# Three-layer graph network followed by a top-two mixture-of-experts block

A Trainium2 kernel in raw Bass, and a series of changes to it. Each change is traced through the code, then its result is given.

Node rows are handled in `NT` tiles of 128 and edges in `ET` tiles; three graph layers run first, then a final loop applies a router, eight experts and a residual addition to each tile. Every engine has its own instruction stream, and semaphores, many of them counted per buffer slot, order the traffic between them. The tensor engine makes many of the products from high, low and cross parts in PSUM; the scalar engine makes high parts, rescales partial sums and applies exponentials and gated ReLUs; the vector engine makes the remaining parts, the statistics and the selection. GPSIMD does indirect gathers and scatters and the gate arithmetic, while the sync engine loads and stores rows. Many late-stage tensors are placed at fixed offsets over buffers that earlier stages have finished with.

## The inputs

The reference program's inputs, by name, type and shape:

~~~text
x: float32 [10000, 512]
src: int32 [20000]
dst: int32 [20000]
L0_gnn_Wl0: float32 [512, 512]
L0_gnn_bl0: float32 [512]
L0_gnn_Wr0: float32 [512, 512]
L0_gnn_a0: float32 [512]
L0_gnn_Wl1: float32 [512, 512]
L0_gnn_bl1: float32 [512]
L0_gnn_Wr1: float32 [512, 512]
L0_gnn_a1: float32 [512]
L0_gnn_Wl2: float32 [512, 512]
L0_gnn_bl2: float32 [512]
L0_gnn_Wr2: float32 [512, 512]
L0_gnn_a2: float32 [512]
L0_ffn_Wr: float32 [512, 8]
L0_ffn_br: float32 [8]
L0_ffn_W1: float32 [8, 512, 64]
L0_ffn_b1: float32 [8, 64]
L0_ffn_W2: float32 [8, 64, 512]
L0_ffn_b2: float32 [8, 512]
~~~

## The kernel

This version passes the check below. Parts that the changes do not touch are left out, as marked.

~~~python
from contextlib import ExitStack
import concourse.bass as bass
from concourse import mybir
ALU = mybir.AluOpType
ACT = mybir.ActivationFunctionType
AX = mybir.AxisListType
F32 = mybir.dt.float32
F32R = mybir.dt.float32r
BF16 = mybir.dt.bfloat16
I32 = mybir.dt.int32
U32 = mybir.dt.uint32
P = 128
EPS = 1e-5
FAR = 1 << 22
STEP = 2.0 ** 12
UNDER = 1.0 - 2.0 ** -13
FIRST, LATE = 3, 9
RING = 8
AWAY = 26
def at(i, c, ring):
    return i * ring + c, c % ring, i + c // ring
def build(nc, x, src, dst, Wl, bl, Wr, al, Wg, bg, W1, b1, W2, b2, out):
    N, D = x.shape
    E = src.shape[0]
    X = W1.shape[0]
    F = W1.shape[2]
    C = D // P
    LAYERS = len(Wl)
    NT = -(-N // P)
    ET = -(-E // P)
    ER = E - (ET - 1) * P
    NR = N - (NT - 1) * P
    PAIRS = NT // 2
    assert D == 512 and X * F == 512 and X == 8 and NT == 2 * PAIRS + 1 and ET == 4 * PAIRS + 1
    EB = ET - P
    ZERO = ET * P
    BLOCKS = [(0, P), (1, EB)]
    def uses(slot):
        return PAIRS + (slot == 0)
    y_d = nc.dram_tensor("y_rows", (NT * P, D), F32, kind="Internal").ap()
    s_d = nc.dram_tensor("sum_rows", (ET * P + 1, D), F32, kind="Internal").ap()
    z_d = nc.dram_tensor("z_rows", (AWAY * P, D), F32, kind="Internal").ap()
    b2_d = nc.dram_tensor("b2_rows", (4 * X, D), F32, kind="Internal").ap()
    with ExitStack() as ctx:
        def sb(name, shape, dt=F32):
            return ctx.enter_context(nc.sbuf_tensor(name, shape, dt))
        def pb(name, shape, dt=F32):
            return ctx.enter_context(nc.psum_tensor(name, shape, dt))
        def sem(name):
            return ctx.enter_context(nc.semaphore(name))
        def sems(name, n):
            return [sem(f"{name}{k}") for k in range(n)]
# ... lines 53 to 80 left out
        LG, EX, TOP, CW, HIGH, LOW = (X * k for k in (0, 1, 2, 3, 4, 6))
        STAT, MEAN, VAR, RSTD, SHIFT, LOWEST, SUM, INV, IDX, TOPW = 0, 6, 7, 8, 9, 10, 11, 12, 13, 15
        op = sb("op", [P, 2, 8])
        LO, HI, DST, START, HEAD, BEGUN, NEXT, PREV = range(8)
# ... lines 85 to 100 left out
        down_high = nc.alloc_sbuf_tensor_at("down_high", [P, C, D], F32R, offset=res_at + 56 * D)
        down_low = nc.alloc_sbuf_tensor_at("down_low", [P, C, D], F32R, offset=res_at + 72 * D)
        down_cross = nc.alloc_sbuf_tensor_at("down_cross", [P, C, D], F32R, offset=res_at + 88 * D)
        h_high = nc.alloc_sbuf_tensor_at("h_high", [P, D], F32R, offset=wz_at)
        h_low = nc.alloc_sbuf_tensor_at("h_low", [P, D], F32R, offset=wz_at + 4 * D)
        h_cross = nc.alloc_sbuf_tensor_at("h_cross", [P, D], F32R, offset=wz_at + 8 * D)
        xhs = nc.alloc_sbuf_tensor_at("xhs", [P, 2, D], F32R, offset=wy_at)
        xls = nc.alloc_sbuf_tensor_at("xls", [P, 2, D], F32R, offset=wy_at + 8 * D)
        xcs = nc.alloc_sbuf_tensor_at("xcs", [P, 2, D], F32R, offset=hw_at)
        b2s = nc.alloc_sbuf_tensor_at("b2s", [P, D], F32R, offset=hw_at + 8 * D)
        avec = nc.alloc_sbuf_tensor_at("avec", [P, D], F32, offset=hw_at + 12 * D)
        wy = nc.alloc_sbuf_tensor_at("wy", [P, C, D], F32, offset=wy_at)
        w_high = nc.alloc_sbuf_tensor_at("w_high", [P, C, D], F32R, offset=wy_at)
        w_low = nc.alloc_sbuf_tensor_at("w_low", [P, C, D], F32R, offset=wz_at)
# ... lines 115 to 129 left out
        def tmp(k, n=P):
            return res[:, NT - 8 + k // 4, (k % 4) * P:(k % 4) * P + n]
# ... lines 132 to 139 left out
        def int_rows(name, b):
            return tmp(ints[name][b]).bitcast(I32)
        def flt_rows(name, b):
            return tmp(flts[name][b])
# ... lines 144 to 148 left out
        def psZ(l, s):
            return (psY[s] if l == 0 else (psH, psM)[s])[:, :]
# ... lines 151 to 232 left out
        down_ps = sem("down_ps")
        down_wide = sem("down_wide")
        top_set = sem("top_set")
        gchain = sem("gchain")
        cw_made = sem("cw_made")
        pad_set = sem("pad_set")
        block = ctx.enter_context(nc.Block())
        def all_turns(eng, signals, rounds, step=1):
            for slot, s in enumerate(signals):
                eng.wait_ge(s, rounds * uses(slot) * step)
        def turns(eng, n, fresh):
            if fresh:
                yield 0
            with eng.Fori(1 if fresh else 0, n) as i:
                yield i
        def each_pair(eng, step, fresh):
            for i in turns(eng, PAIRS, fresh):
                for c in range(2):
                    step(i, c)
            step(PAIRS, 0)
        def span(eng, first, last):
            if eng is nc.tensor:
                yield from range(first, last)
            else:
                with eng.Fori(first, last) as i:
                    yield i
        def each_split(eng, step):
            for c in range(2):
                step(0, c)
            for i in span(eng, 1, PAIRS - 1):
                for c in range(2):
                    step(i, c)
            for t in range(NT - 3, NT):
                step(t // 2, t % 2)
        def each_four(eng, step, fresh):
            for i in turns(eng, PAIRS, fresh):
                for c in range(4):
# ... lines 270 to 283 left out
        START_SLOT = (1, 0)
        MEND_SLOT = (2, 3)
# ... lines 286 to 291 left out
        def rows_of(t, n=P):
            return slice(t * P, t * P + n) if isinstance(t, int) else bass.ds(t * P, n)
        def kept(t, n=P):
            return res[0:n, t, :] if isinstance(t, int) else res[0:n, bass.ds(t, 1), :].rearrange("p a d -> p (a d)")
# ... lines 296 to 301 left out
        def node_of(k):
            return k + AWAY if k < NT - AWAY else k - (NT - AWAY)
        def place(k):
            return k + AWAY if k < NT - AWAY else k - (NT - AWAY) + AWAY
# ... lines 306 to 311 left out
        def _(sp):
# ... lines 313 to 316 left out
            def store_y(i, c, k):
                t, s, n = at(i, c, 2)
                sp.wait_ge(y_sb[s], k * uses(s) + n + 1)
                sp.dma_start(y_d[rows_of(t)], outs[:, s, :]).then_inc(y_st[s], 16)
# ... lines 321 to 342 left out
            def load_own(k):
                t, s, n = node_of(k), k % 2, k // 2
                sp.wait_ge(var_in[s], uses(s) + n)
                r = NR if t == NT - 1 else P
                sp.dma_start(outs[0:r, s, :], x[rows_of(t, r)]).then_inc(xe_in[s], 16)
            def make_room():
                for a in range(0, AWAY, 2):
# ... lines 350 to 378 left out
                    sp.wait_ge(mend_st, 32 * LAYERS)
                    for k in range(4):
                        load_own(k)
                all_turns(sp, z_sb, l + 1)
                if l + 1 < LAYERS:
                    each_pair(sp, lambda i, c: store_y(i, c, l + 1), True)
            def store_out(k):
                t, s, n = node_of(k), k % 2, k // 2
                r = NR if t == NT - 1 else P
                sp.wait_ge(o_sb[s], n + 1)
                sp.dma_start(out[rows_of(t, r)], kept(place(k), r)).then_inc(o_st[s], 16)
            def bring_back(j):
                for s in range(2):
                    sp.wait_ge(o_st[s], 16 * (j + 1))
                a = 2 * j
                sp.dma_start(res[:, AWAY + a:AWAY + a + 2, :], z_d[a * P:(a + 2) * P].rearrange("(t p) d -> p t d", p=P))\
                  .then_inc(z_back, 16)
            for k in range(4, NT):
                load_own(k)
                if k >= 6:
                    store_out(k - 6)
                j = k - AWAY - 4
                if 0 <= j < AWAY // 2:
                    bring_back(j)
            for k in range(NT - 6, NT):
                store_out(k)
            all_turns(sp, o_st, 1, 16)
            sp.wait_ge(zero_st, 16)
        @block.gpsimd
        def _(pool):
            pool.memset(int_rows("src", 1), 0).then_inc(ids_pad, 1)
            pool.memset(int_rows("dst", 1), -1).then_inc(ids_pad, 1)
            load_x(pool, 0, 0, rows, xn_ready, 0, x_in)
            load_x(pool, 0, 1, rows, xn_ready, 0, x_in)
            pool.iota(iota[:, :], pattern=[[1, P]], base=0, channel_multiplier=0,
                      allow_small_or_imprecise_dtypes=True).then_inc(const_set, 1)
            pool.memset(ident[:, :], 0.0).then_inc(const_set, 1)
            pool.memset(hTs0[:, 0:2 * P], 1.0).then_inc(const_set, 1)
            pool.memset(hTs0[:, 2 * P:3 * P], 0.0).then_inc(const_set, 1)
# ... lines 418 to 424 left out
            for b, r in BLOCKS:
                pool.iota(op[:, b, START:START + 1], pattern=[[0, 1]], base=b * P * P, channel_multiplier=P,
                          allow_small_or_imprecise_dtypes=True).then_inc(const_set, 1)
            pool.iota(group, pattern=[[0, 1]], base=0, channel_multiplier=1).then_inc(const_set, 1)
            pool.memset(half, -0.5).then_inc(const_set, 1)
            pool.wait_ge(const_set, 11)
            def rstd(i, c, k):
                t, s, n = at(i, c, 2)
                pool.wait_ge(var_in[s], k * uses(s) + n + 1)
                pool.tensor_tensor(st[:, s, RSTD:RSTD + 1], st[:, s, VAR:VAR + 1], half, ALU.pow)\
                    .then_inc(rstd_in[s], 1)
# ... lines 436 to 456 left out
            for l in range(LAYERS):
# ... lines 458 to 476 left out
                for b, r in BLOCKS:
                    pool.wait_ge(mend_add, 2 * l + b + 1)
                    pool.indirect_dma_start(out=s_d, out_offset=bass.IndirectOffsetOnAxis(
                                                ap=ixf[0:r, 2 + b:3 + b], axis=0),
                                            in_=rows[0:r, MEND_SLOT[b], :], in_offset=None,
                                            bounds_check=ZERO, oob_is_err=False).then_inc(mend_st, 16)
                if l + 1 == LAYERS:
                    pool.memset(cwT[:, :, :].bitcast(F32), 0.0).then_inc(pad_set, 1)
# ... lines 485 to 489 left out
            def gather_own(k, read, rounds):
                s, n = k % 2, k // 2
                pool.wait_ge(read[s], rounds * uses(s) + n)
                pool.indirect_dma_start(out=rows[:, s, :], out_offset=None, in_=s_d,
                                        in_offset=bass.IndirectOffsetOnAxis(ap=col(nodeI, node_of(k)), axis=0),
                                        bounds_check=ZERO).then_inc(node_in[s], 16)
            def scale_shift(k):
                s, n = k % 2, k // 2
                rstd(n, s, 1)
                pool.wait_ge(rstd_in[s], uses(s) + n + 1)
                pool.tensor_scalar(st[:, s, SHIFT:SHIFT + 1], st[:, s, MEAN:MEAN + 1], st[:, s, RSTD:RSTD + 1], -1.0,
                                   ALU.mult, ALU.mult).then_inc(shift_in[s], 1)
            def gates(k):
                s, n = k % 2, k // 2
                def gate(a):
                    return sm[:, s, a:a + X]
                pool.wait_ge(top_set, k + 1)
                for a, j in ((LG, 0), (EX, 1)):
                    pool.tensor_scalar(gate(a), iota[:, 0:X], st[:, s, IDX + j:IDX + j + 1], st[:, s, TOPW + j:TOPW + j + 1],
                                       ALU.is_equal, ALU.mult).then_inc(gchain, 1)
                pool.wait_ge(hg_sb[s], n)
                pool.wait_ge(cw_set[s], n)
                pool.wait_ge(gchain, 2 * (k + 1))
                pool.tensor_tensor(gate(CW), gate(LG), gate(EX), ALU.add).then_inc(cw_made, 1)
            gather_own(0, xn_ready, LAYERS)
            gather_own(1, xn_ready, LAYERS)
            scale_shift(0)
            gather_own(2, var_in, 1)
            scale_shift(1)
            gather_own(3, var_in, 1)
            for k in range(NT):
                gates(k)
                if k + 2 < NT:
                    scale_shift(k + 2)
                if k + 4 < NT:
                    gather_own(k + 4, var_in, 1)
        @block.tensor
        def _(pe):
            def transposes(dest, tile, signal=None):
                for c in range(C):
                    mm = pe.transpose(dest[:, c * P:(c + 1) * P], tile[:, c * P:(c + 1) * P], ident[:, :])
                if signal is not None:
                    mm.then_inc(signal, 1)
            def turn_lists():
                pe.wait_ge(rows_set, 1)
                for b, r in BLOCKS:
                    for k, name in enumerate(("src", "lo", "hi", "head")):
                        mm = pe.transpose(psS[b][:, k * P:k * P + r], flt_rows(name, b)[0:r, :], ident[0:r, 0:r])
                    mm.then_inc(lists_ps, 1)
            def x_transpose(i, c, k):
                t, s, n = at(i, c, 2)
                pe.wait_ge(xn_ready[s], k * uses(s) + n + 1)
                pe.wait_ge(xT_kept[s], k * uses(s) + n)
                transposes(psT[s], rows[:, 2 + s, :], xT_ps[s])
            def kept_product(dest, t, w, signal):
                for c in range(C):
                    mm = pe.matmul(dest, part(t, c), w[:, c, :], start=(c == 0), stop=(c == C - 1))
                mm.then_inc(signal, 1)
            def y_product(i, c, k):
                t, s, n = at(i, c, 2)
                pe.wait_ge(xT_kept[s], k * uses(s) + n + 1)
                pe.wait_ge(y_sb[s], k * uses(s) + n)
                kept_product(psY[s][:, :], t, wy, y_ps[s])
            def y_high(i, c, k):
# ... lines 554 to 556 left out
                for q in range(C):
                    mm = pe.matmul(psY[s][:, :], x_high[:, q * P:(q + 1) * P], w_high[:, q, :],
                                   start=(q == 0), stop=False, skip_group_check=True)
                mm.then_inc(hh_ps, 1)
            def y_low(i, c, k):
                t, s, n = at(i, c, 2)
                pe.wait_ge(xl_set, (k - 1) * NT + t + 1)
                for q in range(C):
                    mm = pe.matmul(psY[s][:, :], x_low[:, q * P:(q + 1) * P], w_low[:, q, :],
                                   start=False, stop=(q == C - 1), skip_group_check=True)
                mm.then_inc(ll_ps, 1)
            def y_cross(i, c, k):
                t, s, n = at(i, c, 2)
                pe.wait_ge(xd_set[s], (k - 1) * uses(s) + n + 1)
                pe.wait_ge(wide[s], (k - 1) * uses(s) + n + 1)
                for q in range(C):
                    mm = pe.matmul(psY[s][:, :], x_cross[:, s, q * P:(q + 1) * P], w_cross[:, q, :],
                                   start=False, stop=(q == C - 1), skip_group_check=True)
                mm.then_inc(y_ps[s], 1)
            def count(i, c, start=False):
                t, g, n = at(i, c, 4)
                pe.wait_ge(oh_set[g], 2 * (n + 1))
                pe.matmul(psH[:, 0:NT], onehot[:, g, 0:P], onehot[:, g, P:P + NT], start=start, stop=True,
                          skip_group_check=True).then_inc(oh_used[g], 1)
            def first_dense():
                x_transpose(0, 0, 0)
                turn_lists()
                pe.wait_ge(wy_in, 16)
                y_product(0, 0, 0)
                count(0, 0, True)
                count(0, 1)
                count(0, 2)
                x_transpose(0, 1, 0)
                y_product(0, 1, 0)
                x_transpose(0, 2, 0)
                count(0, 3)
                count(0, 4)
                for i in range(1, PAIRS):
                    for c in range(2):
                        x_transpose(i, c + 1, 0)
                        y_product(i, c, 0)
                        count(i, 2 * c + 1)
                        count(i, 2 * c + 2)
                y_product(PAIRS, 0, 0)
            def dense(k):
                pe.wait_ge(high_parts, k)
                x_transpose(0, 2, k)
                if k == 1:
                    pe.wait_ge(z_sb[0], uses(0))
                def tile(i, c):
# ... lines 607 to 619 left out
            def plan_counts():
# ... lines 621 to 624 left out
                for b, r in BLOCKS:
                    mm = pe.transpose(psH[:, (1 + b) * P:(1 + b) * P + r], openlo[b][0:r, :], ident[0:r, 0:r])
                mm.then_inc(plan_ps, 1)
            def plan_heads():
                pe.wait_ge(plan_rp, 1)
                for b, r in BLOCKS:
                    mm = pe.matmul(psS[b][0:r, 0:NT], openlo[b][:, 0:r], starts, start=True, stop=True)
                mm.then_inc(plan_hf, 1)
            def z_product(i, c, l):
                t, s, n = at(i, c, 2)
# ... lines 635 to 662 left out
            for l in range(LAYERS):
# ... lines 664 to 692 left out
                for b, r in BLOCKS:
                    for kb, kr in BLOCKS[b:]:
                        pe.wait_ge(mend_in[kb], 16 * (l + 1))
                        mm = pe.matmul(psS[b][0:r, :], mendM[0:kr, kb, b * P:b * P + r],
                                       rows[0:kr, START_SLOT[kb], :], start=(kb == b), stop=(kb == 1))
                    mm.then_inc(mend_ps, 1)
                for node in late[2:-2]:
                    z_product(*node, l)
# ... lines 701 to 703 left out
                for node in late[-2:]:
                    z_product(*node, l)
            def x_turn(k):
                s, n = k % 2, k // 2
                pe.wait_ge(xn_ready[s], LAYERS * uses(s) + n + 1)
                pe.wait_ge(xd_set[s], (LAYERS - 1) * uses(s) + n)
                transposes(psT[s], rows[:, 2 + s, :], xT_ps[s])
            def router(k):
                s, n = k % 2, k // 2
                pe.wait_ge(xh_set, (LAYERS - 1) * NT + k + 1)
                pe.wait_ge(xl_set, (LAYERS - 1) * NT + k + 1)
                if k > 0:
                    pe.wait_ge(lg_sb[1 - s], (k - 1) // 2 + 1)
                for q in range(C):
                    pe.matmul(psM[:, 0:2 * X], xhs[:, s, q * P:(q + 1) * P], wg2[:, q, :], start=(q == 0), stop=False)
                for q in range(C):
                    mm = pe.matmul(psM[:, 0:2 * X], xls[:, s, q * P:(q + 1) * P], wg2[:, q, :], start=False,
                                   stop=(q == C - 1))
                mm.then_inc(lg_ps[s], 1)
            def up_parts(k):
                s, n = k % 2, k // 2
                pe.wait_ge(hg_sb[s], n)
                for q in range(C):
                    pe.matmul(psY[s][:, :], xhs[:, s, q * P:(q + 1) * P], up_high[:, q, :],
                              start=(q == 0), stop=False, skip_group_check=True)
                for q in range(C):
                    mm = pe.matmul(psY[s][:, :], xls[:, s, q * P:(q + 1) * P], up_low[:, q, :],
                                   start=False, stop=(q == C - 1), skip_group_check=True)
                mm.then_inc(ll_ps, 1)
            def up_across(k):
                s, n = k % 2, k // 2
                pe.wait_ge(xd_set[s], (LAYERS - 1) * uses(s) + n + 1)
                pe.wait_ge(wide[s], (LAYERS - 1) * uses(s) + n + 1)
                for q in range(C):
                    mm = pe.matmul(psY[s][:, :], xcs[:, s, q * P:(q + 1) * P], up_cross[:, q, :],
                                   start=False, stop=False, skip_group_check=True)
                pe.matmul(psY[s][:, :], twos[:, :], b1s[:, :], start=False, stop=True, skip_group_check=True)\
                  .then_inc(y_ps[s], 1)
            def hidden_turn(k):
                s, n = k % 2, k // 2
                pe.wait_ge(hg_sb[s], n + 1)
                if k > 0:
                    pe.wait_ge(hid_cross, k)
                    pe.wait_ge(cw_sb[1 - s], (k - 1) // 2 + 1)
                transposes(psS[0], outs[:, 2 + s, :], hT_ps[s])
                pe.wait_ge(cw_set[s], n + 1)
                pe.transpose(psS[1][0:4 * X, 0:P], sm[:, s, HIGH:HIGH + 4 * X], ident[:, :])\
                  .then_inc(cw_ps[s], 1)
            def down_parts(k):
                s, n = k % 2, k // 2
                if k > 0:
                    pe.wait_ge(o_sb[1 - s], (k - 1) // 2 + 1)
                pe.wait_ge(hid_high, k + 1)
                for q in range(C):
                    pe.matmul(psH[:, :], h_high[:, q * P:(q + 1) * P], down_high[:, q, :],
                              start=(q == 0), stop=False, skip_group_check=True)
                pe.wait_ge(hid_low, k + 1)
                for q in range(C):
                    mm = pe.matmul(psH[:, :], h_low[:, q * P:(q + 1) * P], down_low[:, q, :],
                                   start=False, stop=(q == C - 1), skip_group_check=True)
                mm.then_inc(down_ps, 1)
            def down_across(k):
                s, n = k % 2, k // 2
# ... lines 767 to 770 left out
                              start=False, stop=False, skip_group_check=True)
                pe.wait_ge(cw_sb[s], n + 1)
                pe.matmul(psH[:, :], cwT[:, s, :], b2s[:, :], start=False, stop=True, skip_group_check=True)\
                  .then_inc(o_ps[s], 1)
            x_turn(0)
            all_turns(pe, z_sb, LAYERS)
            pe.wait_ge(ex_set, 2 * C + 3)
            for k in range(NT):
                router(k)
                up_parts(k)
                if k + 1 < NT:
                    x_turn(k + 1)
                if k == 2:
                    pe.wait_ge(b2_back, 16)
                if k >= 2:
                    down_parts(k - 2)
                up_across(k)
                if k >= 1:
                    hidden_turn(k - 1)
                if k >= 2:
                    down_across(k - 2)
            down_parts(NT - 2)
            hidden_turn(NT - 1)
# ... lines 794 to 797 left out
        def _(act):
            def copy(o, i_, signal):
                act.activation(o, i_, ACT.Copy).then_inc(signal, 1)
            def keep_xT(i, c, k):
                t, s, n = at(i, c, 2)
                act.wait_ge(xT_ps[s], k * uses(s) + n + 1)
                if k == 0:
                    copy(kept(t), psT[s][:, :], xT_kept[s])
                    return
                act.activation(psS[s][:, :], psT[s][:, :], ACT.Relu, scale=-1.0).then_inc(neg_ps[s], 1)
                act.wait_ge(neg_ps[s], (k - 1) * uses(s) + n + 1)
                for q in range(C):
# ... lines 810 to 812 left out
            def widen(i, c, k):
                t, s, n = at(i, c, 2)
                act.wait_ge(ll_ps, (k - 1) * NT + t + 1)
                act.activation(psY[s][:, :], psY[s][:, :], ACT.Copy, scale=1.0 + 1.0 / STEP).then_inc(wide[s], 1)
            def take_y(i, c, k):
                t, s, n = at(i, c, 2)
# ... lines 819 to 834 left out
                all_turns(act, xd_set, l)
                act.dma_start(bvec[:, :], bl[l].partition_broadcast(P)).then_inc(bvec_in, 16)
            def store_sums(i, c, l):
                t, g, n = at(i, c, 4)
                act.wait_ge(seg_sb[g], l * uses(g) + n + 1)
                act.dma_start(s_d[rows_of(t)], outs[:, g, :]).then_inc(seg_st[g], 16)
            act.wait_ge(acol_set, 1)
            for l in range(LAYERS):
                if l > 0:
                    for g in range(4):
                        act.wait_ge(seg_st[g], 16 * l * uses(g))
                    act.wait_ge(mend_add, 2 * l)
                keep_xT(0, 0, l)
                if l == 0:
                    for i in turns(act, PAIRS, True):
                        for c in range(2):
# ... lines 851 to 881 left out
                        store_sums(*e, l)
            def x_top(k):
                s, n = k % 2, k // 2
                act.wait_ge(xT_ps[s], LAYERS * uses(s) + n + 1)
                act.wait_ge(y_ps[s], LAYERS * uses(s) + n)
                act.activation(xhs[:, s, :], psT[s][:, :], ACT.Copy, scale=UNDER).then_inc(xh_set, 1)
            def exps(k):
                s, n = k % 2, k // 2
                act.wait_ge(lg_sb[s], n + 1)
                act.activation(sm[:, s, EX:EX + X], sm[:, s, LG:LG + X], ACT.Exp, scale=-1.0,
                               bias=st[:, s, LOWEST:LOWEST + 1], accum_out=st[:, s, SUM:SUM + 1])\
                   .then_inc(p_sb[s], 1)
            def up_wide(k):
                s, n = k % 2, k // 2
                act.wait_ge(ll_ps, (LAYERS - 1) * NT + k + 1)
                act.activation(psY[s][:, :], psY[s][:, :], ACT.Copy, scale=1.0 + 1.0 / STEP).then_inc(wide[s], 1)
            def gated(k):
                s, n = k % 2, k // 2
                act.wait_ge(y_ps[s], LAYERS * uses(s) + n + 1)
                act.wait_ge(cw_made, k + 1)
                act.wait_ge(hT_ps[s], n)
                for e in range(X):
                    cols = slice(e * F, (e + 1) * F)
                    g_ = act.activation(outs[:, 2 + s, cols], psY[s][:, cols], ACT.Relu,
                                        scale=sm[:, s, CW + e:CW + e + 1])
                g_.then_inc(hg_sb[s], 1)
            def norm(k):
                s, n = k % 2, k // 2
                act.wait_ge(shift_in[s], n + 1)
                act.activation(rows[:, 2 + s, :], kept(place(k)), ACT.Identity, scale=st[:, s, RSTD:RSTD + 1],
                               bias=st[:, s, SHIFT:SHIFT + 1]).then_inc(xn_ready[s], 1)
            def h_top(k):
                s, n = k % 2, k // 2
                act.wait_ge(down_ps, k)
                act.wait_ge(hT_ps[s], n + 1)
                act.activation(h_high[:, :], psS[0][:, :], ACT.Copy, scale=UNDER).then_inc(hid_high, 1)
                act.wait_ge(o_ps[s], n)
                act.wait_ge(cw_ps[s], n + 1)
                copy(cwT[0:4 * X, s, :], psS[1][0:4 * X, 0:P], cw_sb[s])
            def widen_down(k):
                act.wait_ge(down_ps, k + 1)
                act.activation(psH[:, :], psH[:, :], ACT.Copy, scale=1.0 + 1.0 / STEP).then_inc(down_wide, 1)
            act.wait_ge(mend_add, 2 * LAYERS)
            act.wait_ge(pad_set, 2)
            norm(0)
            x_top(0)
            for k in range(NT):
                if k >= 2:
                    h_top(k - 2)
                if k + 1 < NT:
                    norm(k + 1)
                if k >= 1:
                    gated(k - 1)
                exps(k)
                up_wide(k)
                if k + 1 < NT:
                    x_top(k + 1)
                if k >= 2:
                    widen_down(k - 2)
            h_top(NT - 2)
            gated(NT - 1)
            widen_down(NT - 2)
            h_top(NT - 1)
            widen_down(NT - 1)
        @block.vector
        def _(dve):
            done = [0]
            def link(ins):
                done[0] += 1
                ins.then_inc(vchain, 1)
                dve.wait_ge(vchain, done[0])
            def linker(tile, per):
                k = [0]
# ... lines 955 to 960 left out
                return one
            def copy(o, i_):
                return dve.tensor_copy(o, i_)
            def split_dst():
                dve.wait_ge(ids_in, 96)
                for b, r in BLOCKS:
                    dve.tensor_scalar(int_rows("lo", b)[0:r], int_rows("dst", b)[0:r], P - 1, None,
                                      ALU.bitwise_and).then_inc(vchain, 1)
                    dve.tensor_scalar(int_rows("hi", b)[0:r], int_rows("dst", b)[0:r], 7, None,
                                      ALU.arith_shift_right).then_inc(vchain, 1)
                    dve.tensor_copy(flt_rows("dst", b)[0:r], int_rows("dst", b)[0:r]).then_inc(vchain, 1)
                    dve.tensor_copy(flt_rows("src", b)[0:r], int_rows("src", b)[0:r]).then_inc(vchain, 1)
                done[0] += 8
                dve.wait_ge(vchain, done[0])
            def set_heads():
                dve.wait_ge(const_set, 10)
                for b, r in BLOCKS:
                    val, dstf = flt_rows("val", b), flt_rows("dst", b)
                    dve.tensor_copy(flt_rows("lo", b)[0:r], int_rows("lo", b)[0:r]).then_inc(vchain, 1)
                    dve.tensor_copy(flt_rows("hi", b)[0:r], int_rows("hi", b)[0:r]).then_inc(vchain, 1)
                    dve.memset(val[0:r, 0:1], 0.0).then_inc(vchain, 1)
                    dve.tensor_copy(op[0:r, b, DST:DST + 1], dstf[0:r, 0:1]).then_inc(vchain, 1)
                    dve.tensor_tensor(val[0:r, 1:P], dstf[0:r, 1:P], dstf[0:r, 0:P - 1], ALU.not_equal)\
                       .then_inc(vchain, 1)
                done[0] += 10
                dve.wait_ge(vchain, done[0])
                for b, r in BLOCKS:
                    val = flt_rows("val", b)
                    dve.tensor_copy(op[0:r, b, LO:LO + 1], flt_rows("lo", b)[0:r, 0:1]).then_inc(vchain, 1)
                    dve.tensor_copy(op[0:r, b, HI:HI + 1], flt_rows("hi", b)[0:r, 0:1]).then_inc(vchain, 1)
                    dve.tensor_tensor(val[0:r, 1:P], val[0:r, 1:P], iota[0:r, 1:P], ALU.mult).then_inc(vchain, 1)
                done[0] += 6
                dve.wait_ge(vchain, done[0])
                for b, r in BLOCKS:
                    val = flt_rows("val", b)
                    link(dve.tensor_tensor_scan(flt_rows("head", b)[0:r], val[0:r], val[0:r], 0.0,
                                                ALU.max, ALU.max))
                dve.sem_inc(rows_set, 1)
            def take_lists():
                dve.wait_ge(lists_ps, 2)
                for b, r in BLOCKS:
                    for k, table in enumerate((srcT[:, :], loT, hiT, headT[:, :])):
                        dve.tensor_copy(table[:, b * P:b * P + r], psS[b][:, k * P:k * P + r]).then_inc(vchain, 1)
                done[0] += 8
                dve.wait_ge(vchain, done[0])
                dve.sem_inc(lists_set, 1)
            def split_b2():
                dve.wait_ge(b2_in, 64)
                link(dve.tensor_scalar(group, group, 3, 1, ALU.arith_shift_right, ALU.bitwise_and))
                link(copy(is_low, group))
                link(dve.tensor_scalar(is_high, is_low, -1.0, 1.0, ALU.mult, ALU.add))
                link(copy(b2high.bitcast(F32R), b2raw))
                link(dve.tensor_tensor(b2raw, b2raw, b2high, ALU.subtract))
                link(dve.tensor_scalar(b2raw, b2raw, is_low, None, ALU.mult))
                dve.scalar_tensor_tensor(b2s[0:4 * X, :], b2high, is_high, b2raw, ALU.mult, ALU.add).then_inc(b2_set, 1)
            def carry(k):
                dve.memset(scrap[:, k:k + 1], 0.0)
# ... lines 1018 to 1023 left out
            def variance(s):
                var = st[:, s, VAR:VAR + 1]
                dve.tensor_scalar(var, var, EPS, None, ALU.add).then_inc(var_in[s], 1)
            def norm_x(i, c, one=None):
                t, s, n = at(i, c, 2)
                dve.wait_ge(x_in[s], 16 * (n + 1))
                moments(s, rows[:, s, :], one or linker(t, 2))
            def norm_x_end(i, c):
                t, s, n = at(i, c, 2)
                dve.wait_ge(xT_ps[s], n)
                dve.wait_ge(rstd_in[s], n + 1)
                dve.tensor_scalar(rows[:, 2 + s, :], rows[:, s, :], st[:, s, MEAN:MEAN + 1],
                                  st[:, s, RSTD:RSTD + 1], ALU.subtract, ALU.mult).then_inc(xn_ready[s], 1)
            def one_hot(i, c):
                t, g, n = at(i, c, 4)
                dve.wait_ge(oh_used[g], n)
                dve.tensor_scalar(onehot[:, g, 0:P], iota[:, :], col(loT, t), None, ALU.is_equal)\
                   .then_inc(oh_set[g], 1)
                dve.tensor_scalar(onehot[:, g, P:P + NT], iota[:, 0:NT], col(hiT, t), None, ALU.is_equal)\
                   .then_inc(oh_set[g], 1)
            norm_x(0, 0, link)
            split_dst()
            norm_x_end(0, 0)
            dve.wait_ge(acol_in, 16 * (LAYERS - 1))
            dve.tensor_scalar(acol[:, :, :], acol[:, :, :], -1.0, None, ALU.mult).then_inc(acol_set, 1)
            set_heads()
            norm_x(0, 1, link)
            norm_x_end(0, 1)
            take_lists()
            for c in range(4):
                one_hot(0, c)
            norm_x(0, 2, link)
            split_b2()
            done[0] -= 2 * 3
            with dve.Fori(1, PAIRS) as i:
                for c in range(2):
                    norm_x_end(i, c)
                    one_hot(i, 2 * c)
                    one_hot(i, 2 * c + 1)
                    norm_x(i, c + 1)
            norm_x_end(PAIRS, 0)
            one_hot(PAIRS, 0)
            done[0] += 2 * NT
            def make_plan():
                for g in range(4):
                    dve.wait_ge(oh_used[g], uses(g))
                link(copy(counts, psH[:, 0:NT]))
                link(dve.tensor_scalar(rdeg[:, :], counts, 1.0, None, ALU.max))
# ... lines 1072 to 1205 left out
            def x_parts(k):
                s, n = k % 2, k // 2
                dve.wait_ge(y_ps[s], LAYERS * uses(s) + n)
                dve.wait_ge(xh_set, (LAYERS - 1) * NT + k + 1)
                dve.tensor_tensor(xls[:, s, :], psT[s][:, :], xhs[:, s, :].bitcast(F32), ALU.subtract)\
                   .then_inc(xl_set, 1)
                dve.wait_ge(xl_set, (LAYERS - 1) * NT + k + 1)
                dve.scalar_tensor_tensor(xcs[:, s, :], xls[:, s, :].bitcast(F32), -(1.0 + STEP), psT[s][:, :],
                                         ALU.mult, ALU.add).then_inc(xd_set[s], 1)
            def h_parts(k):
                s, n = k % 2, k // 2
                dve.wait_ge(hid_high, k + 1)
                dve.tensor_tensor(h_low[:, :], psS[0][:, :], h_high[:, :].bitcast(F32), ALU.subtract).then_inc(hid_low, 1)
                dve.wait_ge(hid_low, k + 1)
                dve.wait_ge(o_ps[1 - s], (k + 1) // 2)
                dve.scalar_tensor_tensor(h_cross[:, :], h_low[:, :].bitcast(F32), -(1.0 + STEP), psS[0][:, :],
                                         ALU.mult, ALU.add).then_inc(hid_cross, 1)
            def gate_parts(k):
                s, n = k % 2, k // 2
                high, low = (sm[:, s, a:a + 2 * X].rearrange("p (g e) -> p g e", g=2) for a in (HIGH, LOW))
                twice = sm[:, s, CW:CW + X].unsqueeze(1).to_broadcast([P, 2, X])
                dve.wait_ge(cw_made, k + 1)
                dve.wait_ge(cw_ps[s], n)
                link(dve.tensor_copy(high.bitcast(F32R), twice))
                dve.tensor_tensor(low, twice, high, ALU.subtract).then_inc(cw_set[s], 1)
            def experts(k, ahead=True, own=True):
                s, n, na = k % 2, k // 2, k // 2 + 1
                if ahead:
                    degree, own_x = col(rdeg, node_of(k + 2)), kept(place(k + 2))
                a, v, q = rows[:, s, :], rows[:, 2 + s, :], outs[:, s, :]
                def stat(k, size=1):
                    return st[:, s, k:k + size]
                def gate(k, size=X):
                    return sm[:, s, k:k + size]
                if own:
                    dve.wait_ge(lg_ps[s], n + 1)
                    k_lg = step(dve.scalar_tensor_tensor(gate(LG), psM[:, 0:X], -1.0, bgs[:, :],
                                                         ALU.mult, ALU.subtract))
                    after(k_lg)
                    k_lg = step(dve.tensor_tensor(gate(LG), gate(LG), psM[:, X:2 * X], ALU.subtract))
                if ahead:
                    if k + 2 == NT - AWAY:
                        dve.wait_ge(z_back, 16 * (AWAY // 2))
                    dve.wait_ge(node_in[s], 16 * ((LAYERS - 1) * uses(s) + na + 1))
                    k_a = step(dve.scalar_tensor_tensor(a, a, degree, own_x, ALU.mult, ALU.add))
                if own:
                    after(k_lg)
                    dve.tensor_reduce(stat(LOWEST), gate(LG), AX.X, ALU.min).then_inc(lg_sb[s], 1)
                if ahead:
                    after(k_a)
                    dve.wait_ge(xT_ps[s], LAYERS * uses(s) + na)
                    step(dve.scalar_tensor_tensor(v, a, 0.0, avec[:, :], ALU.min, ALU.mult))
                    dve.wait_ge(xe_in[s], 16 * (na + 1))
# ... lines 1259 to 1280 left out
                    after(k_bn)
                    carry(3)
                    k_var = step(dve.bn_aggr(stat(MEAN, 2), stat(STAT, 6)))
                if ahead:
                    after(k_var)
                    variance(s)
            def finish(k):
                s, n = k % 2, k // 2
                dve.wait_ge(o_ps[s], n + 1)
                dve.tensor_tensor(kept(place(k)), psH[:, :], kept(place(k)), ALU.add).then_inc(o_sb[s], 1)
            def step(ins):
                done[0] += 1
                ins.then_inc(vchain, 1)
                return done[0]
            def after(k):
                dve.wait_ge(vchain, k)
            for l in range(LAYERS):
# ... lines 1298 to 1348 left out
                        take_z(*node, l)
                all_turns(dve, z_sb, l + 1)
                if l + 1 < LAYERS:
                    each_split(dve, lambda i, c: split_x(i, c, l + 1))
            x_parts(0)
            for k in range(NT):
                if k >= 3:
                    finish(k - 3)
                if k >= 2:
                    h_parts(k - 2)
                if k >= 1:
                    gate_parts(k - 1)
                experts(k, ahead=(k + 2 < NT))
                if k + 1 < NT:
                    x_parts(k + 1)
            finish(NT - 3)
            h_parts(NT - 2)
            gate_parts(NT - 1)
            finish(NT - 2)
            h_parts(NT - 1)
            finish(NT - 1)
_INS = ["x", "src", "dst"] + [f"L0_gnn_{k}{l}" for l in range(3) for k in ("Wl", "bl", "Wr", "a")] \
    + [f"L0_ffn_{k}" for k in ("Wr", "br", "W1", "b1", "W2", "b2")]
def kernel(**inputs):
    import numpy as _np
    import concourse.bacc as _bacc
    from concourse import mybir as _mybir
    from concourse.bass_utils import run_bass_kernel_spmd as _run
    nc = _bacc.Bacc("TRN2", target_bir_lowering=False, num_devices=1)
    arrays, aps = {}, {}
    for name in _INS:
        a = _np.ascontiguousarray(inputs[name])
        arrays[f"in_{name}"] = a
        aps[name] = nc.dram_tensor(f"in_{name}", a.shape, _mybir.dt.from_np(a.dtype), kind="ExternalInput").ap()
    out = nc.dram_tensor("out_rows", inputs["x"].shape, F32, kind="ExternalOutput").ap()
    gnn = {k: [aps[f"L0_gnn_{k}{l}"] for l in range(3)] for k in ("Wl", "bl", "Wr", "a")}
    build(nc, aps["x"], aps["src"], aps["dst"], gnn["Wl"], gnn["bl"], gnn["Wr"], gnn["a"],
          *(aps[f"L0_ffn_{k}"] for k in ("Wr", "br", "W1", "b1", "W2", "b2")), out)
    r = _run(nc, [arrays], core_ids=[0])
    return r.results[0]["out_rows"]
~~~

## The check

Each version is built for the chip and then run in the instruction-level simulator with its race detector on. The run must end, and the outputs must be finite and agree with the reference within bounds. A version can fail by a data race (a PSUM bank conflict among them), a semaphore race, a deadlock, NaN or inf, wrong values, a read of memory that it has not written, or a refusal by the build. The simulator fills memory that was never written with NaN and refuses most reads of bytes that still belong to an earlier tile.

## Change 1, to the kernel above

~~~diff
--- before.py
+++ after.py
@@ -104,6 +104,7 @@
         h_high = nc.alloc_sbuf_tensor_at("h_high", [P, D], F32R, offset=wz_at)
         h_low = nc.alloc_sbuf_tensor_at("h_low", [P, D], F32R, offset=wz_at + 4 * D)
         h_cross = nc.alloc_sbuf_tensor_at("h_cross", [P, D], F32R, offset=wz_at + 8 * D)
+        added = nc.alloc_sbuf_tensor_at("added", [P, D], F32, offset=wz_at + 12 * D)
         xhs = nc.alloc_sbuf_tensor_at("xhs", [P, 2, D], F32R, offset=wy_at)
         xls = nc.alloc_sbuf_tensor_at("xls", [P, 2, D], F32R, offset=wy_at + 8 * D)
         xcs = nc.alloc_sbuf_tensor_at("xcs", [P, 2, D], F32R, offset=hw_at)
@@ -236,6 +237,7 @@
         gchain = sem("gchain")
         cw_made = sem("cw_made")
         pad_set = sem("pad_set")
+        base_st = sems("base_st", 2)
         block = ctx.enter_context(nc.Block())
         def all_turns(eng, signals, rounds, step=1):
             for slot, s in enumerate(signals):
@@ -382,26 +384,25 @@
                 all_turns(sp, z_sb, l + 1)
                 if l + 1 < LAYERS:
                     each_pair(sp, lambda i, c: store_y(i, c, l + 1), True)
-            def store_out(k):
+            def store_base(k):
                 t, s, n = node_of(k), k % 2, k // 2
                 r = NR if t == NT - 1 else P
-                sp.wait_ge(o_sb[s], n + 1)
-                sp.dma_start(out[rows_of(t, r)], kept(place(k), r)).then_inc(o_st[s], 16)
+                sp.wait_ge(var_in[s], uses(s) + n + 1)
+                sp.wait_ge(base_st[s], 16 * n)
+                sp.dma_start(out[rows_of(t, r)], kept(place(k), r)).then_inc(base_st[s], 16)
             def bring_back(j):
                 for s in range(2):
                     sp.wait_ge(o_st[s], 16 * (j + 1))
                 a = 2 * j
                 sp.dma_start(res[:, AWAY + a:AWAY + a + 2, :], z_d[a * P:(a + 2) * P].rearrange("(t p) d -> p t d", p=P))\
                   .then_inc(z_back, 16)
-            for k in range(4, NT):
-                load_own(k)
-                if k >= 6:
-                    store_out(k - 6)
+            for k in range(NT):
+                if k + 4 < NT:
+                    load_own(k + 4)
+                store_base(k)
                 j = k - AWAY - 4
                 if 0 <= j < AWAY // 2:
                     bring_back(j)
-            for k in range(NT - 6, NT):
-                store_out(k)
             all_turns(sp, o_st, 1, 16)
             sp.wait_ge(zero_st, 16)
         @block.gpsimd
@@ -517,12 +518,22 @@
             gather_own(2, var_in, 1)
             scale_shift(1)
             gather_own(3, var_in, 1)
+            def add_out(k):
+                t, s, n = node_of(k), k % 2, k // 2
+                r = NR if t == NT - 1 else P
+                pool.wait_ge(o_sb[s], n + 1)
+                pool.wait_ge(base_st[s], 16 * (n + 1))
+                pool.dma_start(out[rows_of(t, r)], added[0:r, :], accum_op=ALU.add).then_inc(o_st[s], 16)
             for k in range(NT):
                 gates(k)
                 if k + 2 < NT:
                     scale_shift(k + 2)
                 if k + 4 < NT:
                     gather_own(k + 4, var_in, 1)
+                if k >= 3:
+                    add_out(k - 3)
+            for k in range(NT - 3, NT):
+                add_out(k)
         @block.tensor
         def _(pe):
             def transposes(dest, tile, signal=None):
@@ -921,11 +932,18 @@
             def widen_down(k):
                 act.wait_ge(down_ps, k + 1)
                 act.activation(psH[:, :], psH[:, :], ACT.Copy, scale=1.0 + 1.0 / STEP).then_inc(down_wide, 1)
+            def take_out(k):
+                s, n = k % 2, k // 2
+                act.wait_ge(o_ps[s], n + 1)
+                act.wait_ge(o_st[1 - s], 16 * ((k + 1) // 2))
+                copy(added[:, :], psH[:, :], o_sb[s])
             act.wait_ge(mend_add, 2 * LAYERS)
             act.wait_ge(pad_set, 2)
             norm(0)
             x_top(0)
             for k in range(NT):
+                if k >= 3:
+                    take_out(k - 3)
                 if k >= 2:
                     h_top(k - 2)
                 if k + 1 < NT:
@@ -938,11 +956,14 @@
                     x_top(k + 1)
                 if k >= 2:
                     widen_down(k - 2)
+            take_out(NT - 3)
             h_top(NT - 2)
             gated(NT - 1)
             widen_down(NT - 2)
             h_top(NT - 1)
+            take_out(NT - 2)
             widen_down(NT - 1)
+            take_out(NT - 1)
         @block.vector
         def _(dve):
             done = [0]
@@ -1284,10 +1305,6 @@
                 if ahead:
                     after(k_var)
                     variance(s)
-            def finish(k):
-                s, n = k % 2, k // 2
-                dve.wait_ge(o_ps[s], n + 1)
-                dve.tensor_tensor(kept(place(k)), psH[:, :], kept(place(k)), ALU.add).then_inc(o_sb[s], 1)
             def step(ins):
                 done[0] += 1
                 ins.then_inc(vchain, 1)
@@ -1352,8 +1369,6 @@
                     each_split(dve, lambda i, c: split_x(i, c, l + 1))
             x_parts(0)
             for k in range(NT):
-                if k >= 3:
-                    finish(k - 3)
                 if k >= 2:
                     h_parts(k - 2)
                 if k >= 1:
@@ -1361,12 +1376,9 @@
                 experts(k, ahead=(k + 2 < NT))
                 if k + 1 < NT:
                     x_parts(k + 1)
-            finish(NT - 3)
             h_parts(NT - 2)
             gate_parts(NT - 1)
-            finish(NT - 2)
             h_parts(NT - 1)
-            finish(NT - 1)
 _INS = ["x", "src", "dst"] + [f"L0_gnn_{k}{l}" for l in range(3) for k in ("Wl", "bl", "Wr", "a")] \
     + [f"L0_ffn_{k}" for k in ("Wr", "br", "W1", "b1", "W2", "b2")]
 def kernel(**inputs):
~~~

The final residual addition moves from `finish` on the vector engine to HBM: `store_base` writes the residual rows, `take_out` copies `psH` into `added`, and `add_out` accumulates it into `out`. Two things are to be checked: whether each accumulate into `out` starts only after its `base_st` store has landed, and whether the waits among `take_out`, `add_out` and `down_parts` on `o_sb` and `o_st` form no cycle.

`store_base(k)` waits for `var_in[s]` at `uses(s) + n + 1`, raised by `variance(s)`; the same count stands behind `norm(k)`'s read of `kept(place(k))`. It also waits for `base_st[s]` at `16 * n`, so each slot has one store in flight, and its own 16 makes `16 * (n + 1)`. `add_out(k)` waits for exactly that count. The Trainium skill's page "DMA: Bandwidth & Descriptors" says that the full 16 means all data has landed, so the accumulate finds finished rows.

`take_out(k)` waits for `o_ps` of tile k and for `16 * ((k + 1) // 2)` on `o_st[1 - s]`, which is `add_out(k - 1)` landed, so `added` is free. `add_out(k - 1)` needs `o_sb` from `take_out(k - 1)`, an earlier tile. In scalar turn k `take_out(k - 3)` needs `down_across(k - 3)` from tensor turn k - 1, and `down_parts(k - 2)` of tensor turn k needs it.

After the loop `take_out(NT - 3)` precedes `widen_down(NT - 2)`, and `take_out(NT - 2)` precedes `widen_down(NT - 1)`. Each `down_parts` therefore gets its `o_sb` before the scalar engine waits on `down_ps`.

Verdict: it passes the check.

Result: the version passed the check.

## Change 2, to the kernel above

~~~diff
--- before.py
+++ after.py
@@ -580,24 +580,20 @@
                           skip_group_check=True).then_inc(oh_used[g], 1)
             def first_dense():
                 x_transpose(0, 0, 0)
-                turn_lists()
+                x_transpose(0, 1, 0)
                 pe.wait_ge(wy_in, 16)
                 y_product(0, 0, 0)
-                count(0, 0, True)
-                count(0, 1)
-                count(0, 2)
-                x_transpose(0, 1, 0)
+                turn_lists()
+                x_transpose(1, 0, 0)
                 y_product(0, 1, 0)
-                x_transpose(0, 2, 0)
-                count(0, 3)
-                count(0, 4)
-                for i in range(1, PAIRS):
-                    for c in range(2):
-                        x_transpose(i, c + 1, 0)
-                        y_product(i, c, 0)
-                        count(i, 2 * c + 1)
-                        count(i, 2 * c + 2)
-                y_product(PAIRS, 0, 0)
+                for t in range(2, NT):
+                    if t + 1 < NT:
+                        x_transpose((t + 1) // 2, (t + 1) % 2, 0)
+                    y_product(t // 2, t % 2, 0)
+                    for e in (2 * t - 4, 2 * t - 3):
+                        count(e // 4, e % 4, e == 0)
+                for e in range(2 * NT - 4, ET):
+                    count(e // 4, e % 4)
             def dense(k):
                 pe.wait_ge(high_parts, k)
                 x_transpose(0, 2, k)
@@ -838,9 +834,9 @@
                 t, g, n = at(i, c, 4)
                 act.wait_ge(seg_sb[g], l * uses(g) + n + 1)
                 act.dma_start(s_d[rows_of(t)], outs[:, g, :]).then_inc(seg_st[g], 16)
-            act.wait_ge(acol_set, 1)
             for l in range(LAYERS):
                 if l > 0:
+                    act.wait_ge(acol_set, 1)
                     for g in range(4):
                         act.wait_ge(seg_st[g], 16 * l * uses(g))
                     act.wait_ge(mend_add, 2 * l)
@@ -1044,24 +1040,32 @@
             norm_x(0, 0, link)
             split_dst()
             norm_x_end(0, 0)
+            norm_x(0, 1, link)
+            norm_x_end(0, 1)
+            set_heads()
+            norm_x(0, 2, link)
+            norm_x_end(1, 0)
+            take_lists()
+            one_hot(0, 0)
+            one_hot(0, 1)
+            norm_x(1, 1, link)
+            norm_x_end(1, 1)
+            one_hot(0, 2)
+            one_hot(0, 3)
+            norm_x(1, 2, link)
+            split_b2()
             dve.wait_ge(acol_in, 16 * (LAYERS - 1))
             dve.tensor_scalar(acol[:, :, :], acol[:, :, :], -1.0, None, ALU.mult).then_inc(acol_set, 1)
-            set_heads()
-            norm_x(0, 1, link)
-            norm_x_end(0, 1)
-            take_lists()
-            for c in range(4):
-                one_hot(0, c)
-            norm_x(0, 2, link)
-            split_b2()
-            done[0] -= 2 * 3
-            with dve.Fori(1, PAIRS) as i:
+            done[0] -= 2 * 5
+            with dve.Fori(2, PAIRS) as i:
                 for c in range(2):
                     norm_x_end(i, c)
-                    one_hot(i, 2 * c)
-                    one_hot(i, 2 * c + 1)
+                    one_hot(i - 1, 2 * c)
+                    one_hot(i - 1, 2 * c + 1)
                     norm_x(i, c + 1)
             norm_x_end(PAIRS, 0)
+            for c in range(4):
+                one_hot(PAIRS - 1, c)
             one_hot(PAIRS, 0)
             done[0] += 2 * NT
             def make_plan():
~~~

The first dense layer is reordered: transposes and normalisations come earlier, the edge lists, one-hots and counts come later, and the `acol_set` signal and its wait move. Two things are to be checked: whether the new orders on the tensor, scalar and vector engines form no cycle of waits, and whether `done` and the `linker` counts match the `vchain` increments after the five peeled `norm_x` calls.

`y_product(0, 0, 0)` needs `xT_kept[0]` at 1 from `keep_xT(0, 0, 0)`, which needs only `x_transpose(0, 0, 0)` now that the `acol_set` wait sits under `l > 0`. `turn_lists()` needs `rows_set` from `set_heads()`, which precedes `take_lists()` on the vector engine. In vector step t = 2i + c, `norm_x_end` needs the transpose of tile t - 2, and one-hots 2t - 4 and 2t - 3 need counts 2t - 8 and 2t - 7. The tensor engine issues those counts in its step t - 2, after the transpose of tile t - 1, whose `norm_x_end` lies in vector step t - 1. Every wait points backwards. The counts run from 0 to 2NT - 5, then three more, which is `ET` = 2NT - 1.

Each `norm_x` makes two links, as `linker(t, 2)` states. The five peeled calls cover tiles 0 to 4, so after `done[0] -= 2 * 5` tile 5, the loop's first, starts at base + 10, the true count. `norm_x_end` and `one_hot` do not touch `vchain`. The loop adds 2(NT - 5), and `done[0] += 2 * NT` reaches that same total.

Verdict: it passes the check.

Result: the version passed the check.

## Change 3, on top of change 2

~~~diff
--- before.py
+++ after.py
@@ -104,8 +104,10 @@
         h_high = nc.alloc_sbuf_tensor_at("h_high", [P, D], F32R, offset=wz_at)
         h_low = nc.alloc_sbuf_tensor_at("h_low", [P, D], F32R, offset=wz_at + 4 * D)
         h_cross = nc.alloc_sbuf_tensor_at("h_cross", [P, D], F32R, offset=wz_at + 8 * D)
-        xhs = nc.alloc_sbuf_tensor_at("xhs", [P, 2, D], F32R, offset=wy_at)
-        xls = nc.alloc_sbuf_tensor_at("xls", [P, 2, D], F32R, offset=wy_at + 8 * D)
+        x_both = nc.alloc_sbuf_tensor_at("x_both", [P, 2, 2, D], F32R, offset=wy_at)
+        logitT = nc.alloc_sbuf_tensor_at("logitT", [P, 2 * P], F32, offset=wz_at + 12 * D)
+        xhs = x_both[:, 0]
+        xls = x_both[:, 1]
         xcs = nc.alloc_sbuf_tensor_at("xcs", [P, 2, D], F32R, offset=hw_at)
         b2s = nc.alloc_sbuf_tensor_at("b2s", [P, D], F32R, offset=hw_at + 8 * D)
         avec = nc.alloc_sbuf_tensor_at("avec", [P, D], F32, offset=hw_at + 12 * D)
@@ -236,6 +238,8 @@
         gchain = sem("gchain")
         cw_made = sem("cw_made")
         pad_set = sem("pad_set")
+        router_ps = sem("router_ps")
+        logit_set = sem("logit_set")
         block = ctx.enter_context(nc.Block())
         def all_turns(eng, signals, rounds, step=1):
             for slot, s in enumerate(signals):
@@ -705,16 +709,21 @@
                 pe.wait_ge(xd_set[s], (LAYERS - 1) * uses(s) + n)
                 transposes(psT[s], rows[:, 2 + s, :], xT_ps[s])
             def router(k):
-                s, n = k % 2, k // 2
+                s = k % 2
                 pe.wait_ge(xh_set, (LAYERS - 1) * NT + k + 1)
                 pe.wait_ge(xl_set, (LAYERS - 1) * NT + k + 1)
+                pe.wait_ge(logit_set, k)
+                for q in range(C):
+                    mm = pe.matmul(psM[0:2 * X, 0:2 * P], wg2[:, q, :], x_both[:, :, s, q * P:(q + 1) * P],
+                                   start=(q == 0), stop=(q == C - 1))
+                mm.then_inc(router_ps, 1)
+            def router_turn(k):
+                s = k % 2
+                pe.wait_ge(logit_set, k + 1)
                 if k > 0:
                     pe.wait_ge(lg_sb[1 - s], (k - 1) // 2 + 1)
-                for q in range(C):
-                    pe.matmul(psM[:, 0:2 * X], xhs[:, s, q * P:(q + 1) * P], wg2[:, q, :], start=(q == 0), stop=False)
-                for q in range(C):
-                    mm = pe.matmul(psM[:, 0:2 * X], xls[:, s, q * P:(q + 1) * P], wg2[:, q, :], start=False,
-                                   stop=(q == C - 1))
+                for j in range(2):
+                    mm = pe.transpose(psM[:, (2 + j) * P:(3 + j) * P], logitT[:, j * P:(j + 1) * P], ident[:, :])
                 mm.then_inc(lg_ps[s], 1)
             def up_parts(k):
                 s, n = k % 2, k // 2
@@ -774,6 +783,7 @@
             for k in range(NT):
                 router(k)
                 up_parts(k)
+                router_turn(k)
                 if k + 1 < NT:
                     x_turn(k + 1)
                 if k == 2:
@@ -881,6 +891,12 @@
                 act.wait_ge(xT_ps[s], LAYERS * uses(s) + n + 1)
                 act.wait_ge(y_ps[s], LAYERS * uses(s) + n)
                 act.activation(xhs[:, s, :], psT[s][:, :], ACT.Copy, scale=UNDER).then_inc(xh_set, 1)
+            def take_logits(k):
+                s, n = k % 2, k // 2
+                act.wait_ge(router_ps, k + 1)
+                if k > 0:
+                    act.wait_ge(lg_ps[1 - s], (k - 1) // 2 + 1)
+                act.activation(logitT[0:2 * X, :], psM[0:2 * X, 0:2 * P], ACT.Copy, scale=-1.0).then_inc(logit_set, 1)
             def exps(k):
                 s, n = k % 2, k // 2
                 act.wait_ge(lg_sb[s], n + 1)
@@ -924,6 +940,7 @@
             for k in range(NT):
                 if k >= 2:
                     h_top(k - 2)
+                take_logits(k)
                 if k + 1 < NT:
                     norm(k + 1)
                 if k >= 1:
@@ -1241,18 +1258,17 @@
                     return st[:, s, k:k + size]
                 def gate(k, size=X):
                     return sm[:, s, k:k + size]
-                if own:
-                    dve.wait_ge(lg_ps[s], n + 1)
-                    k_lg = step(dve.scalar_tensor_tensor(gate(LG), psM[:, 0:X], -1.0, bgs[:, :],
-                                                         ALU.mult, ALU.subtract))
-                    after(k_lg)
-                    k_lg = step(dve.tensor_tensor(gate(LG), gate(LG), psM[:, X:2 * X], ALU.subtract))
                 if ahead:
                     if k + 2 == NT - AWAY:
                         dve.wait_ge(z_back, 16 * (AWAY // 2))
                     dve.wait_ge(node_in[s], 16 * ((LAYERS - 1) * uses(s) + na + 1))
                     k_a = step(dve.scalar_tensor_tensor(a, a, degree, own_x, ALU.mult, ALU.add))
                 if own:
+                    dve.wait_ge(lg_ps[s], n + 1)
+                    parts = psM[:, 2 * P:4 * P].rearrange("p (h r) -> p h r", h=2)[:, :, 0:2 * X]
+                    k_lg = step(dve.tensor_reduce(gate(LG), parts.rearrange("p h (g e) -> p e h g", g=2), AX.XY, ALU.add))
+                    after(k_lg)
+                    k_lg = step(dve.tensor_tensor(gate(LG), gate(LG), bgs[:, :], ALU.subtract))
                     after(k_lg)
                     dve.tensor_reduce(stat(LOWEST), gate(LG), AX.X, ALU.min).then_inc(lg_sb[s], 1)
                 if ahead:
~~~

The router product now keeps `wg2` stationary and streams `x_both`; `take_logits` copies the negated result to `logitT`, and `router_turn` transposes it back for `experts`. Two things are to be checked: whether the rows of `logitT` that `take_logits` does not write leave the transposed logits correct, and whether the two halves of `psM` are rewritten only after their earlier contents have been read.

`take_logits` writes rows 0 to 15 of `logitT`, all 256 columns, before any transpose reads that name. Rows 16 to 127 lie at `wz_at + 12 * D`, in the first half of `w_low[:, 3, :]`, which `y_low` used as an operand, so they hold written data and not the simulator's NaN. The Trainium skill's page "TensorE: Matmul & The Clock Gate" gives a transpose as `in.T @ identity`: row r of `logitT` becomes column r of a 128-column block. `experts` reads only `[:, :, 0:2 * X]`, columns 0 to 15, which come from the written rows.

Columns 0 to 255 of `psM` are written by `router(k)` and read by `take_logits(k)`; `router(k + 1)` waits for `logit_set` at k + 1. Columns 256 to 511 are written by `router_turn(k)` and read by the `AX.XY` reduce; `router_turn(k + 1)` waits for the `lg_sb` that follows that reduce through `after(k_lg)`. `logitT` itself is rewritten only after `lg_ps[1 - s]`.

`take_logits(k)` needs `router(k)`, issued before `router_turn(k)`, and the `h_top(k - 2)` before it needs `hidden_turn(k - 2)` from tensor turn k - 1, so no wait points forward.

Verdict: it passes the check.

Result: the version passed the check.

## Change 4, on top of change 2

~~~diff
--- before.py
+++ after.py
@@ -834,9 +834,9 @@
                 t, g, n = at(i, c, 4)
                 act.wait_ge(seg_sb[g], l * uses(g) + n + 1)
                 act.dma_start(s_d[rows_of(t)], outs[:, g, :]).then_inc(seg_st[g], 16)
+            act.wait_ge(acol_set, 1)
             for l in range(LAYERS):
                 if l > 0:
-                    act.wait_ge(acol_set, 1)
                     for g in range(4):
                         act.wait_ge(seg_st[g], 16 * l * uses(g))
                     act.wait_ge(mend_add, 2 * l)
~~~

The scalar engine's wait on `acol_set` moves from inside the layer loop, under `l > 0`, to before the loop. Two things are to be checked: whether the vector engine can reach its `acol_set` increment before the scalar engine has run `keep_xT(0, 0, 0)`, and whether `turn_lists`, placed after `y_product(0, 0, 0)`, can signal `lists_ps` without a prior `xT_kept` increment.

The vector engine raises `acol_set` in the `tensor_scalar` on `acol`, which now stands after `take_lists()`, the first one-hots and `split_b2()`. `take_lists()` opens with `dve.wait_ge(lists_ps, 2)`. The scalar engine's first `keep_xT(0, 0, 0)` stands after `act.wait_ge(acol_set, 1)`, so no `copy` into `kept(t)` and no `xT_kept` increment precedes that wait.

On the tensor engine `first_dense` runs `x_transpose(0, 0, 0)` and `x_transpose(0, 1, 0)`, which need `xT_kept` at 0 and go through. `y_product(0, 0, 0)` then needs `xT_kept[0]` at 1. `turn_lists()`, which adds 1 to `lists_ps` for each of two blocks, comes after it in the same stream.

The circle closes. The scalar engine holds at `acol_set` 0, wanting 1. The vector engine, whose increment lies beyond `take_lists()`, holds there at `lists_ps` 0, wanting 2. The tensor engine, whose two increments lie beyond `y_product(0, 0, 0)`, holds at `xT_kept[0]` 0, wanting 1, and that increment is the scalar engine's, behind its own wait.

Verdict: it deadlocks.

Result: the version deadlocked.

~~~text
DeadlockException: Deadlock detected!
simulate(): machine quiescent with 14 timeline(s) still parked — deadlock:
  Core 0: ACT waits for DVE, DVE waits for PE, PE waits for ACT.
  The program has branches, so an instruction said to be still to come may never run.
  Core 0: ACT is stuck at I-18327 (EventSemaphore, just before kernel.py:796): acol_set (Sem121) is 0 and must be >= 1. DVE I-24858 (TensorScalarPtr, kernel.py:1058) would add 1, but comes 36 instructions after I-24802, where DVE is stuck.
  Core 0: DVE is stuck at I-24802 (TensorCopy, kernel.py:999):
~~~

## Change 5, on top of change 1

~~~diff
--- before.py
+++ after.py
@@ -956,7 +956,6 @@
                     x_top(k + 1)
                 if k >= 2:
                     widen_down(k - 2)
-            take_out(NT - 3)
             h_top(NT - 2)
             gated(NT - 1)
             widen_down(NT - 2)
~~~

The call `take_out(NT - 3)` after the scalar engine's main loop is removed. Two things are to be checked: whether `o_sb` still reaches the count that `down_parts(NT - 2)` awaits before the scalar engine blocks in `widen_down(NT - 2)`, and whether `add_out(NT - 3)` still finds tile `NT - 3` in `added`.

The scalar loop calls `take_out(k - 3)` for k from 3 to NT - 1, so it covers tiles 0 to NT - 4. NT is 2 * PAIRS + 1, so the even tiles among them are 0 to NT - 5, and `o_sb[0]` stands at PAIRS - 1. `down_parts(NT - 2)` has s = 1 and waits for `o_sb[0]` at (NT - 3) // 2 + 1 = PAIRS. It is the increment of tile NT - 3 that is missing.

After the loop the scalar engine passes `h_top(NT - 2)` and `gated(NT - 1)`, whose tensor work lies inside the tensor loop, and reaches `widen_down(NT - 2)`, which wants `down_ps` at NT - 1. The loop's `down_parts(0)` to `down_parts(NT - 3)` gave NT - 2. The next increment is in `down_parts(NT - 2)`, held on `o_sb[0]`. The scalar engine's next addition to `o_sb[0]` is `take_out(NT - 1)`, beyond `widen_down(NT - 2)`. Each engine waits for the other.

`add_out(NT - 3)` wants `o_sb[0]` at PAIRS too and holds. Tile NT - 3 is also never copied into `added`, a second fault, but its accumulate is never issued, so the stall is met first.

Verdict: it deadlocks.

Result: the version deadlocked.

~~~text
DeadlockException: Deadlock detected!
simulate(): machine quiescent with 7 timeline(s) still parked — deadlock:
  Core 0: ACT waits for PE, PE waits for ACT.
  The program has branches, so an instruction said to be still to come may never run.
  Core 0: ACT is stuck at I-25268 (Activation, kernel.py:934): down_ps (Sem247) is 77 and must be >= 78. PE I-18604 (Matmult, kernel.py:773) would add 1, but comes 8 instructions after I-18595, where PE is stuck; 1 more instruction would add to it.
  Core 0: PE is stuck at I-18595 (EventSemaphore, just before kernel.py:769): o_sb0 (Sem236) is 38 and must be >= 39. ACT I-25282 (Activation, kernel.py:811) would add 1, but comes 9 instructions after I-25268, where ACT is stuck.
[cut]
~~~

## Change 6, on top of change 3

~~~diff
--- before.py
+++ after.py
@@ -106,8 +106,8 @@
         h_cross = nc.alloc_sbuf_tensor_at("h_cross", [P, D], F32R, offset=wz_at + 8 * D)
         x_both = nc.alloc_sbuf_tensor_at("x_both", [P, 2, 2, D], F32R, offset=wy_at)
         logitT = nc.alloc_sbuf_tensor_at("logitT", [P, 2 * P], F32, offset=wz_at + 12 * D)
-        xhs = x_both[:, 0]
-        xls = x_both[:, 1]
+        xhs = nc.alloc_sbuf_tensor_at("xhs", [P, 2, D], F32R, offset=wy_at)
+        xls = nc.alloc_sbuf_tensor_at("xls", [P, 2, D], F32R, offset=wy_at + 8 * D)
         xcs = nc.alloc_sbuf_tensor_at("xcs", [P, 2, D], F32R, offset=hw_at)
         b2s = nc.alloc_sbuf_tensor_at("b2s", [P, D], F32R, offset=hw_at + 8 * D)
         avec = nc.alloc_sbuf_tensor_at("avec", [P, D], F32, offset=hw_at + 12 * D)
~~~

`xhs` and `xls` become separately allocated tensors at fixed offsets instead of views of `x_both`, which `router` still reads. Two things are to be checked: whether `xhs` and `xls` cover exactly the bytes of `x_both[:, 0]` and `x_both[:, 1]`, and whether the build and race detector accept writes through those names and reads through `x_both` under `xh_set`, `xl_set` and the later reuse waits.

`x_both` is `[P, 2, 2, D]` in four-byte elements, so it spans `16 * D` bytes per partition from `wy_at`. `x_both[:, 0]` is the first `8 * D` bytes and `x_both[:, 1]` the next. The new `xhs` starts at `wy_at`, the new `xls` at `wy_at + 8 * D`, each `[P, 2, D]`, so the bytes and the slot stride of `4 * D` agree exactly.

The names do not. `x_top(0)` writes `xhs[:, s, :]` and `x_parts(0)` writes `xls[:, s, :]`, now tensors of their own and no longer views. `router(0)` waits for `xh_set` and `xl_set`, which both arrive, and then streams `x_both[:, :, s, q * P:(q + 1) * P]`. No write goes through `x_both` any more, and those bytes were last written through `xhs` and `xls`, so for the simulator they belong to other tensors than the one being read. The check refuses such a read, and it is met at the router's first matmul on `x_both`.

The waits themselves are right: `x_top(k)` reuses a slot only after the `y_ps` count of `up_across(k - 2)`. What is broken is the simulator's rule on which tensor owns the bytes; the addresses agree.

Verdict: it reads memory that it has not written, or goes out of bounds.

Result: the version read memory that it had not written, or went out of bounds.

~~~text
RuntimeError: Attempt to read data for sbuf tensor x_both_65 (id: 41) accessed memory that's potentially conflicting with
  - xhs_67 (line 109, 
~~~
